# Cross-attention phase: ordering of the Activation engine's start-up work ahead of the score and softmax loop

A Trainium2 kernel in raw Bass, reviewed for correctness before it was run.

## The reference

~~~python
import numpy as np
import jax
import jax.numpy as jnp
def _softmax(x, axis=-1):
    return jax.nn.softmax(x, axis=axis)
def _gelu(x):
    return jax.nn.gelu(x, approximate=True)
def _silu(x):
    return jax.nn.silu(x)
def _sigmoid(x):
    return jax.nn.sigmoid(x)
def _layernorm(x, axis=-1, eps=1e-05):
    m = jnp.mean(x, axis=axis, keepdims=True)
    v = jnp.var(x, axis=axis, keepdims=True)
    return (x - m) / jnp.sqrt(v + eps)
def _scatter_add(tgt, idx, src, axis=0):
    return tgt.at[idx].add(src)
def _segment_sum(src, seg, n):
    return jax.ops.segment_sum(src, seg, n)
kernel_name = 'mk_decoder_preln_d1_seqx_r4_eaccfa'
def setup_inputs(seed: int=0):
    np.random.seed(seed)
    _w = jnp.asarray
    def _rec_inputs():
        import jax
        import jax.numpy as jnp
        _rk = jax.random.key(seed)
        x = 7.22e-05 + 1 * jax.random.normal(jax.random.fold_in(_rk, 1), (4, 512, 512), jnp.float32)
        _lenS = 512 - jax.random.randint(jax.random.fold_in(_rk, 7), (4,), 0, max(1, 512 // 4) + 1, jnp.int32)
        _lenS2 = 1024 - jax.random.randint(jax.random.fold_in(_rk, 8), (4,), 0, max(1, 1024 // 4) + 1, jnp.int32)
        _ctx_2048P = jax.random.normal(jax.random.fold_in(_rk, 11), (4, 16, 512), jnp.float32)
        _ctx_2048c = jax.random.dirichlet(jax.random.fold_in(_rk, 511), 0.3 * jnp.ones((16,), jnp.float32), (4, 1024))
        _ctx_2048t = jnp.einsum('bsk,bkd->bsd', _ctx_2048c, _ctx_2048P)
        _ctx_2048t = _ctx_2048t * jax.lax.rsqrt(jnp.mean(jnp.square(_ctx_2048t)) + 1e-12) * 0.953939
        ctx_2048 = 4.13588e-05 + 0.999923 * (_ctx_2048t + 0.3 * jax.random.normal(jax.random.fold_in(_rk, 611), (4, 1024, 512), jnp.float32))
        _validS = jnp.arange(512)[None, :] < _lenS[:, None]
        _validS2 = jnp.arange(1024)[None, :] < _lenS2[:, None]
        _causal = jnp.tril(jnp.ones((512, 512), dtype=bool))
        mask_BxS2_bf1 = jnp.ones((4, 1024), dtype=bool)
        return (x, ctx_2048, mask_BxS2_bf1)
    x, ctx_2048, mask_BxS2_bf1 = _rec_inputs()
    def _L0_attn_setup():
        import jax, jax.numpy as jnp
        import numpy as np
        B, T, HID = (2, 512, 512)
        H, D, QC = (16, 128, 128)
        RD, THETA = (64, 10000.0)
        WIN = 128
        G, INTER = (4, 512)
        EPS = 1e-06
        def _rope_cache(t):
            inv = 1.0 / THETA ** (jnp.arange(0, RD, 2, dtype=jnp.float32) / RD)
            ang = jnp.arange(t, dtype=jnp.float32)[:, None] * inv[None, :]
            return (jnp.cos(ang), jnp.sin(ang))
        def _apply_partial_rope(x, cos, sin):
            x_rot, x_pass = (x[..., :RD], x[..., RD:])
            x1, x2 = (x_rot[..., :RD // 2], x_rot[..., RD // 2:])
            r1 = x1 * cos - x2 * sin
            r2 = x1 * sin + x2 * cos
            return jnp.concatenate([r1, r2, x_pass], axis=-1)
        def _rmsnorm(x, w):
            return x * jax.lax.rsqrt(jnp.mean(x * x, axis=-1, keepdims=True) + EPS) * w
        key = jax.random.key(seed)
        ks = jax.random.split(key, 10)
        s = 0.02
        return {'h': jax.random.normal(ks[0], (B, T, HID), jnp.float32), 'wq_comp': jax.random.normal(ks[1], (HID, QC), jnp.float32) * s, 'wq_up': jax.random.normal(ks[2], (QC, H * D), jnp.float32) * s, 'wk': jax.random.normal(ks[3], (HID, D), jnp.float32) * s, 'wv': jax.random.normal(ks[4], (HID, D), jnp.float32) * s, 'q_norm_w': jnp.ones((D,), jnp.float32), 'k_norm_w': jnp.ones((D,), jnp.float32), 'sink_logit': jnp.zeros((H,), jnp.float32), 'out_w1': jax.random.normal(ks[5], (G, H // G * D, INTER), jnp.float32) * s, 'out_w2': jax.random.normal(ks[6], (G * INTER, HID), jnp.float32) * s}
    _L0_attn_all = _L0_attn_setup()
    _L0_attn_in = {k: v for k, v in _L0_attn_all.items() if k in ('wq_comp', 'wq_up', 'wk', 'wv', 'q_norm_w', 'k_norm_w', 'sink_logit', 'out_w1', 'out_w2')}
    del _L0_attn_all
    def _L0_xattn_setup():
        import jax, jax.numpy as jnp
        import numpy as np
        import math
        D_MODEL = 512
        N_Q_HEADS = 16
        N_KV_HEADS = 4
        HEAD_DIM = D_MODEL // N_Q_HEADS
        B = 4
        S = 256
        def _alibi_slopes(num_heads):
            n = 2 ** int(math.floor(math.log2(num_heads)))
            m0 = 2.0 ** (-8.0 / n)
            return m0 ** jnp.arange(1, n + 1, dtype=jnp.float32)
        key = jax.random.key(seed)
        ks = jax.random.split(key, 8)
        xavier = lambda k, fi, fo: jax.random.normal(k, (fi, fo), jnp.float32) * math.sqrt(2.0 / (fi + fo))
        return {'query': jax.random.normal(ks[0], (B, S, D_MODEL), jnp.float32), 'key': jax.random.normal(ks[1], (B, S, D_MODEL), jnp.float32), 'value': jax.random.normal(ks[2], (B, S, D_MODEL), jnp.float32), 'mask': jnp.ones((B, S), dtype=bool), 'Wq': xavier(ks[3], D_MODEL, N_Q_HEADS * HEAD_DIM), 'Wk': xavier(ks[4], D_MODEL, N_KV_HEADS * HEAD_DIM), 'Wv': xavier(ks[5], D_MODEL, N_KV_HEADS * HEAD_DIM), 'Wo': xavier(ks[6], D_MODEL, D_MODEL)}
    _L0_xattn_all = _L0_xattn_setup()
    _L0_xattn_in = {k: v for k, v in _L0_xattn_all.items() if k in ('Wq', 'Wk', 'Wv', 'Wo')}
    del _L0_xattn_all
    def _L0_ffn_setup():
        import jax, jax.numpy as jnp
        import numpy as np
        ACT_BITS = 8
        EPS = 1e-05
        def act_quant(x, bits=ACT_BITS):
            qb = float(2 ** (bits - 1))
            scale = qb / jnp.clip(jnp.max(jnp.abs(x), axis=-1, keepdims=True), EPS)
            xq = jnp.clip(jnp.round(x * scale), -qb, qb - 1) / scale
            return x + jax.lax.stop_gradient(xq - x)
        def weight_quant(w):
            scale = 1.0 / jnp.clip(jnp.mean(jnp.abs(w)), EPS)
            wq = jnp.clip(jnp.round(w * scale), -1.0, 1.0) / scale
            return w + jax.lax.stop_gradient(wq - w)
        def fwht(x):
            shape = x.shape
            n = shape[-1]
            x = x.reshape(-1, n)
            h = 1
            while h < n:
                x = x.reshape(-1, n // (2 * h), 2, h)
                a, b = (x[..., 0, :], x[..., 1, :])
                x = jnp.stack([a + b, a - b], axis=-2).reshape(-1, n)
                h *= 2
            return (x * (1.0 / np.sqrt(n)).astype(np.float32)).reshape(shape)
        def bitlinear(x, w):
            return jnp.einsum('bsh,oh->bso', act_quant(x), weight_quant(w))
        def h_bitlinear(x, w):
            return jnp.einsum('bsh,oh->bso', act_quant(fwht(x)), weight_quant(w))
        key = jax.random.key(seed)
        k1, k2, k3, k4 = jax.random.split(key, 4)
        H, I = (512, 2048)
        B, S = (4, 512)
        std_in = 1.0 / np.sqrt(H)
        std_mid = 1.0 / np.sqrt(I)
        return {'x': jax.random.normal(k1, (B, S, H), dtype=jnp.float32), 'w_gate': jax.random.normal(k2, (I, H), dtype=jnp.float32) * std_in, 'w_up': jax.random.normal(k3, (I, H), dtype=jnp.float32) * std_in, 'w_down': jax.random.normal(k4, (H, I), dtype=jnp.float32) * std_mid}
    _L0_ffn_all = _L0_ffn_setup()
    _L0_ffn_in = {k: v for k, v in _L0_ffn_all.items() if k in ('w_gate', 'w_up', 'w_down')}
    del _L0_ffn_all
    return {'x': x, 'ctx_2048': ctx_2048, 'mask_BxS2_bf1': mask_BxS2_bf1, 'L0_attn_wq_comp': _L0_attn_in['wq_comp'], 'L0_attn_wq_up': _L0_attn_in['wq_up'], 'L0_attn_wk': _L0_attn_in['wk'], 'L0_attn_wv': _L0_attn_in['wv'], 'L0_attn_q_norm_w': _L0_attn_in['q_norm_w'], 'L0_attn_k_norm_w': _L0_attn_in['k_norm_w'], 'L0_attn_sink_logit': _L0_attn_in['sink_logit'], 'L0_attn_out_w1': _L0_attn_in['out_w1'], 'L0_attn_out_w2': _L0_attn_in['out_w2'], 'L0_xattn_Wq': _L0_xattn_in['Wq'], 'L0_xattn_Wk': _L0_xattn_in['Wk'], 'L0_xattn_Wv': _L0_xattn_in['Wv'], 'L0_xattn_Wo': _L0_xattn_in['Wo'], 'L0_ffn_w_gate': _L0_ffn_in['w_gate'], 'L0_ffn_w_up': _L0_ffn_in['w_up'], 'L0_ffn_w_down': _L0_ffn_in['w_down']}
def reference(x, ctx_2048, mask_BxS2_bf1, L0_attn_wq_comp, L0_attn_wq_up, L0_attn_wk, L0_attn_wv, L0_attn_q_norm_w, L0_attn_k_norm_w, L0_attn_sink_logit, L0_attn_out_w1, L0_attn_out_w2, L0_xattn_Wq, L0_xattn_Wk, L0_xattn_Wv, L0_xattn_Wo, L0_ffn_w_gate, L0_ffn_w_up, L0_ffn_w_down):
    import jax
    import jax.numpy as jnp
    def _L0_attn_ref(h, wq_comp, wq_up, wk, wv, q_norm_w, k_norm_w, sink_logit, out_w1, out_w2):
        import jax, jax.numpy as jnp
        import numpy as np
        B, T, HID = (2, 512, 512)
        H, D, QC = (16, 128, 128)
        RD, THETA = (64, 10000.0)
        WIN = 128
        G, INTER = (4, 512)
        EPS = 1e-06
        def _rope_cache(t):
            inv = 1.0 / THETA ** (jnp.arange(0, RD, 2, dtype=jnp.float32) / RD)
            ang = jnp.arange(t, dtype=jnp.float32)[:, None] * inv[None, :]
            return (jnp.cos(ang), jnp.sin(ang))
        def _apply_partial_rope(x, cos, sin):
            x_rot, x_pass = (x[..., :RD], x[..., RD:])
            x1, x2 = (x_rot[..., :RD // 2], x_rot[..., RD // 2:])
            r1 = x1 * cos - x2 * sin
            r2 = x1 * sin + x2 * cos
            return jnp.concatenate([r1, r2, x_pass], axis=-1)
        def _rmsnorm(x, w):
            return x * jax.lax.rsqrt(jnp.mean(x * x, axis=-1, keepdims=True) + EPS) * w
        b, t, _ = h.shape
        cos, sin = _rope_cache(t)
        q = h @ wq_comp @ wq_up
        q = q.reshape(b, t, H, D).transpose(0, 2, 1, 3)
        q = _rmsnorm(_apply_partial_rope(q, cos, sin), q_norm_w)
        k = _rmsnorm(_apply_partial_rope(h @ wk, cos, sin), k_norm_w)
        v = h @ wv
        i = jnp.arange(t)
        diff = i[:, None] - i[None, :]
        mask = (diff >= 0) & (diff < WIN)
        scale = 1.0 / jnp.sqrt(jnp.asarray(D, h.dtype))
        scores = jnp.einsum('bhtd,bsd->bhts', q, k) * scale
        scores = jnp.where(mask[None, None], scores, jnp.asarray(-1e+30, h.dtype))
        sink = jnp.broadcast_to(sink_logit[None, :, None, None], (b, H, t, 1))
        probs = jax.nn.softmax(jnp.concatenate([scores, sink], axis=-1), axis=-1)
        attn = jnp.einsum('bhts,bsd->bhtd', probs[..., :t], v)
        x = attn.transpose(0, 2, 1, 3).reshape(b, t, G, H // G * D)
        x = jnp.einsum('btgi,gio->btgo', x, out_w1).reshape(b, t, G * INTER)
        return x @ out_w2
    def _L0_xattn_ref(query, key, value, mask, Wq, Wk, Wv, Wo):
        import jax, jax.numpy as jnp
        import numpy as np
        import math
        D_MODEL = 512
        N_Q_HEADS = 16
        N_KV_HEADS = 4
        HEAD_DIM = D_MODEL // N_Q_HEADS
        B = 4
        S = 256
        def _alibi_slopes(num_heads):
            n = 2 ** int(math.floor(math.log2(num_heads)))
            m0 = 2.0 ** (-8.0 / n)
            return m0 ** jnp.arange(1, n + 1, dtype=jnp.float32)
        b, q_len, d = query.shape
        kv_len = key.shape[1]
        G = N_KV_HEADS
        Hpg = N_Q_HEADS // G
        dh = HEAD_DIM
        Q = (query @ Wq).reshape(b, q_len, G, Hpg, dh)
        K = (key @ Wk).reshape(b, kv_len, G, dh)
        V = (value @ Wv).reshape(b, kv_len, G, dh)
        Q = Q / math.sqrt(dh)
        scores = jnp.einsum('bqghd,bkgd->bghqk', Q, K)
        rel = jnp.arange(kv_len, dtype=jnp.float32)[None, :] - jnp.arange(q_len, dtype=jnp.float32)[:, None]
        m = _alibi_slopes(N_Q_HEADS).reshape(1, G, Hpg, 1, 1)
        scores = scores + m * rel[None, None, None]
        neg = jnp.finfo(scores.dtype).min
        scores = jnp.where(mask[:, None, None, None, :], scores, neg)
        w = jax.nn.softmax(scores, axis=-1)
        out = jnp.einsum('bghqk,bkgd->bqghd', w, V)
        out = out.reshape(b, q_len, G * Hpg * dh)
        return out @ Wo
    def _L0_ffn_ref(x, w_gate, w_up, w_down):
        import jax, jax.numpy as jnp
        import numpy as np
        ACT_BITS = 8
        EPS = 1e-05
        def act_quant(x, bits=ACT_BITS):
            qb = float(2 ** (bits - 1))
            scale = qb / jnp.clip(jnp.max(jnp.abs(x), axis=-1, keepdims=True), EPS)
            xq = jnp.clip(jnp.round(x * scale), -qb, qb - 1) / scale
            return x + jax.lax.stop_gradient(xq - x)
        def weight_quant(w):
            scale = 1.0 / jnp.clip(jnp.mean(jnp.abs(w)), EPS)
            wq = jnp.clip(jnp.round(w * scale), -1.0, 1.0) / scale
            return w + jax.lax.stop_gradient(wq - w)
        def fwht(x):
            shape = x.shape
            n = shape[-1]
            x = x.reshape(-1, n)
            h = 1
            while h < n:
                x = x.reshape(-1, n // (2 * h), 2, h)
                a, b = (x[..., 0, :], x[..., 1, :])
                x = jnp.stack([a + b, a - b], axis=-2).reshape(-1, n)
                h *= 2
            return (x * (1.0 / np.sqrt(n)).astype(np.float32)).reshape(shape)
        def bitlinear(x, w):
            return jnp.einsum('bsh,oh->bso', act_quant(x), weight_quant(w))
        def h_bitlinear(x, w):
            return jnp.einsum('bsh,oh->bso', act_quant(fwht(x)), weight_quant(w))
        gate = bitlinear(x, w_gate)
        up = bitlinear(x, w_up)
        intermediate = jax.nn.silu(gate) * up
        return h_bitlinear(intermediate, w_down)
    x = x + _L0_attn_ref(_layernorm(x, axis=-1), L0_attn_wq_comp, L0_attn_wq_up, L0_attn_wk, L0_attn_wv, L0_attn_q_norm_w, L0_attn_k_norm_w, L0_attn_sink_logit, L0_attn_out_w1, L0_attn_out_w2)
    x = x + _L0_xattn_ref(_layernorm(x, axis=-1), ctx_2048, ctx_2048, mask_BxS2_bf1, L0_xattn_Wq, L0_xattn_Wk, L0_xattn_Wv, L0_xattn_Wo)
    x = x + _L0_ffn_ref(_layernorm(x, axis=-1), L0_ffn_w_gate, L0_ffn_w_up, L0_ffn_w_down)
    return x
_drawn_inputs = setup_inputs
def setup_inputs(seed=0):
    import zlib
    import numpy as np
    out = dict(_drawn_inputs(seed))
    spreads = {'L0_attn_q_norm_w': (1.0, 0.6),
     'L0_attn_k_norm_w': (1.0, 0.6),
     'L0_attn_sink_logit': (0.0, 0.8)}
    factors = {}
    for name, (base, spread) in spreads.items():
        noise = np.random.default_rng([zlib.crc32(name.encode()), seed]).standard_normal(out[name].shape)
        drawn = base * np.exp(spread * noise) if base else spread * noise
        out[name] = jnp.asarray(drawn.astype(out[name].dtype))
    for name, factor in factors.items():
        out[name] = (out[name] * factor).astype(out[name].dtype)
    return out
~~~

## The kernel before

This version failed with a data race:

~~~text
RaceCondition: Single-core race (core 0)
WRITE(x_p) without proper synchronization with prior op READ(x_p) which is Activation instruction #803, but this WRITE is only synchronized with Activation instructions through #802.
Prior Instruction I-9886 : ACT Activation out=[dt.float32r@x_K_set+394240:[[4096, 4], [1, 3072]]] in=[dt.float32@x_p_set+393216:[[4096, 4], [0, 3], [1, 1024]], 0, 1, 0] func=ActivationFunctionType.Copy  update:S[x_k_rows_ready]++1
Current Instruction I-9889 : ACT Activation wait:S[x_valid_ready]>=1 out=[dt.float32@x_p_set:[[4096, 128], [1, 1024]]] in=[dt.float32@x_ps_b_set:[[1024, 128], [1, 1024]], 0, dt.float32@x_any_valid_set:[[2, 128], [1, 1]], 0] func=ActivationFunctionType.Exp  update:S[x_exp_ready]++1
~~~

Parts that the change does not touch are left out, as marked.

~~~python
import concourse.bass as bass
from concourse import mybir
from contextlib import ExitStack
F32 = mybir.dt.float32
F32R = mybir.dt.float32r
BF16 = mybir.dt.bfloat16
U8 = mybir.dt.uint8
ALU = mybir.AluOpType
ACT = mybir.ActivationFunctionType
AXX = mybir.AxisListType.X
P = 128
B, T, D = 4, 512, 512
DC = D // P
TILES = B * T // P
TPB = T // P
H1 = 16
G1 = 4
GROUPS = H1 // G1
STEPS = TILES * GROUPS
SPB = TPB * GROUPS
ROT = 64
EPS_RMS = 1e-6
EPS_LN = 1e-5
QSCALE = 32 ** -0.5
F = 2048
FFN_CHUNKS = 24
MAGIC = 1.5 * 2.0 ** 23
EPS_Q = 1e-5
BIG = 1e30
# ... lines 30 to 36 left out
class CrossFetch:
    def __init__(self, nc, stack, shared, ctx_t, wq, wk, wv):
        def sem(name):
            return stack.enter_context(nc.semaphore("x_" + name))
# ... lines 41 to 60 left out
def decoder_layer(nc, ins, out):
    x1 = nc.dram_tensor("x1_scratch", [B * T, D], F32, kind="Internal").ap()
    x2 = nc.dram_tensor("x2_scratch", [B * T, D], F32, kind="Internal").ap()
    ffn_quant = nc.dram_tensor("ffn_quant", [3, P, 8192], BF16, kind="Internal").ap()
    ffn_total = nc.dram_tensor("ffn_total", [3, P], F32, kind="Internal").ap()
    with ExitStack() as stack:
        shared = stack.enter_context(nc.sbuf_tensor("shared", [P, 9216], F32))
        ident = stack.enter_context(nc.sbuf_tensor("ident", [P, P], F32))
        ident_bf = stack.enter_context(nc.sbuf_tensor("ident_bf", [P, P], BF16))
        rows = stack.enter_context(nc.sbuf_tensor("rows", [P, 3, D], F32))
        x1_stored = [stack.enter_context(nc.semaphore(f"x1_stored{j}")) for j in range(2)]
        x2_stored = [stack.enter_context(nc.semaphore(f"x2_stored{j}")) for j in range(3)]
        w_mean = stack.enter_context(nc.sbuf_tensor("w_mean", [P, 3], F32))
        fetch = CrossFetch(nc, stack, shared, ins["ctx_2048"], ins["L0_xattn_Wq"], ins["L0_xattn_Wk"], ins["L0_xattn_Wv"])
        ffn_x = [shared[:, 8192 + j * D:8192 + (j + 1) * D] for j in range(2)]
        ffn_x_in = [stack.enter_context(nc.semaphore(f"ffn_x_in{j}")) for j in range(2)]
        ffn_in = [stack.enter_context(nc.semaphore(f"ffn_in{m}")) for m in range(3)]
# ... lines 78 to 87 left out
def phase_self_attention(nc, x_rows, x1_rows, wq_comp, wq_up, wk, wv, q_norm_w, k_norm_w, sink,
                         w1t, w2, c_rope, c_window, c_ident, shared, w_mean, ident, ident_bf, rows, x1_stored, ffn_w, ffn_quant, ffn_total, fetch):
    with ExitStack() as stack:
        def sb(name, shape, dt=F32):
            return stack.enter_context(nc.sbuf_tensor("a_" + name, shape, dt))
        def ps(name, shape=(P, 512)):
            return stack.enter_context(nc.psum_tensor("a_" + name, list(shape), F32))
        sems = []
        def sem(name):
            sems.append(stack.enter_context(nc.semaphore("a_" + name)))
# ... lines 98 to 205 left out
        CS = range(-9, STEPS + 3)
# ... lines 207 to 698 left out
HX, HPG, DH = 16, 4, 32
GX = HX // HPG
S = 1024
KB = S // P
MASKED = 2.0 ** 127
HEADS = B * HX
ROWS = 3 * DH
def phase_cross_attention(nc, x1_rows, x2_rows, ctx_t, mask, wo, c_slopes, c_slope_cols, c_key_rows, shared, ident, rows, x1_stored,
                          x2_stored, fetch, ffn_quant, ffn_in, ffn_x, ffn_x_in):
    with ExitStack() as stack:
        def sb(name, shape, dt=F32):
            return stack.enter_context(nc.sbuf_tensor("x_" + name, shape, dt))
        def ps(name, shape):
            return stack.enter_context(nc.psum_tensor("x_" + name, list(shape), F32))
        sems = []
        def sem(name):
            sems.append(stack.enter_context(nc.semaphore("x_" + name)))
# ... lines 716 to 734 left out
        Q = sb("Q", [P, HX, T], F32R)
        K = sb("K", [P, GX, S], F32R)
        V = sb("V", [P, 2, 6, GX, 3 * DH], F32R)
# ... lines 738 to 759 left out
        k_spread = [sem(f"k_spread{g}") for g in range(GX)]
        ones_ready, half_ready, q_rows_ready, k_rows_ready, mask_ready, valid_ready = (
            sem(n) for n in ("ones_ready", "half_ready", "q_rows_ready", "k_rows_ready", "mask_ready", "valid_ready"))
        stats_ready, mv_ready, var_ready, rstd_ready, bias_ready, h_ready = (
            sem(n) for n in ("stats_ready", "mv_ready", "var_ready", "rstd_ready", "bias_ready", "h_ready"))
# ... lines 765 to 776 left out
        UNITS = [(c, r) for c in range(-2, HEADS + 1) for r in range(4)]
        ORDER = (("Q", 2, 0), ("Q", 3, 0), ("K", 0, 1), ("K", 1, 1), ("V", 0, 1), ("out", 0, -1), ("out", 1, -1), ("out", 2, -1),
                 ("out", 3, -1), ("Q", 0, 1), ("V", 1, 1), ("Q", 1, 1))
        pieces, finished, finished_at = {}, [], {}
        for b in range(-1, B):
            jobs = [(name, i, b + later) for name, i, later in ORDER if 0 <= b + later < B]
            if b < 0:
                jobs = [("V", 0, 0)]
            if b == 0:
                jobs = [("V", 1, 0)] + jobs
            for n, job in enumerate(jobs):
                for k in range(4):
                    pieces[divmod(4 * HX * b + 5 * n + k if b >= 0 else k - 4, 4)] = job, k
                finished.append(job)
                finished_at[divmod(4 * HX * b + 5 * n + 3 if b >= 0 else -1, 4)] = job
        def norm_of(c, r):
            b, hh = divmod(c, HX)
            return (hh - 2, b + 1) if r == 3 and 0 <= c < HEADS and 2 <= hh < 6 and b + 1 < B else None
        def jobs_until(name, part, batch):
            return finished.index((name, part, batch)) + 1
        def unit_before(c, r):
            return (c, r - 1) if r else (c - 1, 3)
        def q_stage(g, b):
            return (p_hi[:, g, 0, :], p_lo[:, g, 0, :]) if b == 0 and g < 2 else (q_hi[:, :], q_lo[:, :])
        def scores_bank(n):
            return ps_b if n < 8 and n % 2 else ps_a
        def queries_spread(g, b):
            return 192 * (b + 1) - (48 if g == 0 else 0)
        def last_rows(i):
            return hT[:, 0, :] if i == 0 else x1t[:, (TPB * (B - 1) + i) % 3, :]
        stack.callback(clear_semaphores, nc, sems + fetch.sems + x1_stored)
        block = stack.enter_context(nc.Block())
        @block.sync
        def _(sp):
            def load_x1(b, i):
                sp.dma_start(xt[:, i, :], x1_rows[b * T + i * P:b * T + (i + 1) * P, :]).then_inc(x1_in[i], 16)
            def load_ctx(b, j):
                sp.dma_start(ctxT[:, j], ctx_t[b, :, j * 512:(j + 1) * 512].rearrange("(c p) n -> p c n", p=P))\
                    .then_inc(ctx_in[j], 16)
            def load_mask(b):
                sp.dma_start(mask_u8[:, :], mask[b:b + 1, :].broadcast_to([P, S])).then_inc(mask_in, 16)
            def load_residual(b, i):
                k = TPB * b + i
                if k >= 3:
                    sp.wait_ge(x2_stored[k % 3], 16 * (k // 3))
                sp.dma_start(x1t[:, k % 3, :], x1_rows[k * P:(k + 1) * P, :]).then_inc(res_in[k % 3], 16)
            def store_x2(b, i):
                k = TPB * b + i
                sp.wait_ge(job_read, jobs_until("out", i, b))
                sp.dma_start(x2_rows[k * P:(k + 1) * P, :], x1t[:, k % 3, :]).then_inc(x2_stored[k % 3], 16)
            def spread_keys(b, g):
                if b:
                    sp.wait_ge(job_read, jobs_until("K", 1, b))
                    sp.wait_ge(b_ready, 4 * (HX * (b - 1) + HPG * (g + 1)))
                else:
                    sp.wait_ge(first_k_lo_ready, 2)
                    sp.wait_ge(k_rows_ready, 2 if g else 1)
                sp.wait_ge(mask_ready, 2 * (b + 1))
                rows = slice(g * DH, (g + 1) * DH)
                sp.dma_start(K[0:DH, g, :].bitcast(F32), k_hi[rows, :].bitcast(F32)).then_inc(k_spread[g], 16)
                sp.dma_start(K[DH:2 * DH, g, :].bitcast(F32), k_lo[rows, :].bitcast(F32)).then_inc(k_spread[g], 16)
                sp.dma_start(K[2 * DH:3 * DH, g, :].bitcast(F32), k_hi[rows, :].bitcast(F32)).then_inc(k_spread[g], 16)
                for j in range(2):
                    sp.dma_start(K[ROWS + 2:ROWS + 3, g, j * 512:(j + 1) * 512].bitcast(F32), mask_row[32 * j:32 * j + 1, :])\
                        .then_inc(k_spread[g], 16)
            def spread_queries(b, g):
                if b or g >= 2:
                    sp.wait_ge(job_read, jobs_until("Q", g, b))
                else:
                    sp.wait_ge(first_q_ready, g + 1)
                if b:
                    sp.wait_ge(b_ready, 4 * (HX * (b - 1) + HPG * (g + 1)))
                hi, lo = q_stage(g, b)
                for j in range(1 if b == g == 0 else 0, HPG):
                    rows = slice(j * DH, (j + 1) * DH)
                    sp.dma_start(Q[0:DH, HPG * g + j, :].bitcast(F32), hi[rows, :].bitcast(F32)).then_inc(q_spread[g], 16)
                    sp.dma_start(Q[DH:2 * DH, HPG * g + j, :].bitcast(F32), hi[rows, :].bitcast(F32)).then_inc(q_spread[g], 16)
                    sp.dma_start(Q[2 * DH:3 * DH, HPG * g + j, :].bitcast(F32), lo[rows, :].bitcast(F32)).then_inc(q_spread[g], 16)
            load_mask(0)
            spread_keys(0, 0)
            spread_queries(0, 0)
            spread_keys(0, 1)
            spread_queries(0, 1)
            spread_keys(0, 2)
            spread_keys(0, 3)
            sp.dma_start(wo_sb[:, :, :], wo.rearrange("(c p) n -> p c n", p=P)).then_inc(wo_in, 16)
            for j in range(2):
                sp.wait_ge(x1_stored[j], 16 * (TILES // 2))
            sp.wait_ge(first_norm_made, TPB)
            for i in range(TPB):
                load_x1(1, i)
            sp.wait_ge(job_made, jobs_until("V", 1, 0))
            load_ctx(1, 0)
            load_ctx(1, 1)
            for b in range(B):
                if b:
                    spread_keys(b, 3)
                if b + 1 < B:
                    sp.wait_ge(valid_ready, b + 1)
                    sp.wait_ge(mask_ready, 2 * (b + 1))
                    load_mask(b + 1)
                if b:
                    for i in range(3):
                        load_residual(b - 1, i)
                spread_queries(b, 2)
                spread_queries(b, 3)
                if b + 1 < B:
                    spread_keys(b + 1, 0)
                    if b + 2 < B:
                        sp.wait_ge(norm_made, TPB * (b + 1))
                        for i in range(TPB):
                            load_x1(b + 2, i)
                if b:
                    store_x2(b - 1, 0)
                    load_residual(b - 1, 3)
                if b + 1 < B:
                    spread_keys(b + 1, 1)
                if b:
                    for i in range(1, TPB):
                        store_x2(b - 1, i)
                if b + 1 < B:
                    spread_queries(b + 1, 0)
                    spread_keys(b + 1, 2)
                    spread_queries(b + 1, 1)
                    if b + 2 < B:
                        sp.wait_ge(job_made, jobs_until("V", 1, b + 1))
                        load_ctx(b + 2, 0)
                        load_ctx(b + 2, 1)
            for m, job in enumerate((("V", 1, B - 1), ("Q", 3, B - 1))):
                sp.wait_ge(job_read, jobs_until(*job))
                sp.dma_start(shared[:, m * 4096:(m + 1) * 4096].bitcast(BF16), ffn_quant[m]).then_inc(ffn_in[m], 16)
            for i in range(2):
                sp.wait_ge(x2_stored[i], 16)
                sp.dma_start(ffn_x[i], x2_rows[i * P:(i + 1) * P, :]).then_inc(ffn_x_in[i], 16)
            for i in range(TPB):
                k = TPB * (B - 1) + i
                if i:
                    sp.wait_ge(x2_stored[k % 3], 16 * 4)
                sp.dma_start(last_rows(i), x1_rows[k * P:(k + 1) * P, :]).then_inc(res_in[k % 3] if i else last_in, 16)
            last = len(finished)
            for i in range(TPB):
                k = TPB * (B - 1) + i
                sp.wait_ge(job_read, last + i + 1)
                sp.dma_start(x2_rows[k * P:(k + 1) * P, :], last_rows(i)).then_inc(x2_stored[k % 3] if i else last_stored, 16)
            sp.wait_ge(last_stored, 16)
        @block.scalar
        def _(act):
            act.dma_start(slopes[ROWS:ROWS + 4, :], c_slopes).then_inc(rows_in, 16)
            act.dma_start(key_rows[ROWS:ROWS + 4, :], c_key_rows).then_inc(rows_in, 16)
            act.dma_start(slope_cols[:, :, :].rearrange("p h a -> p (h a)"), c_slope_cols.partition_broadcast(P)).then_inc(cols_in, 16)
            def normed(b, i):
                act.wait_ge(bias_ready, TPB * b + i + 1)
                act.activation(xt[:, i, :], xt[:, i, :], ACT.Identity, scale=ln_rstd[:, i:i + 1], bias=ln_bias[:, i:i + 1])\
                    .then_inc(h_ready, 1)
            def evacuate(name, i, b):
                act.wait_ge(job_made, jobs_until(name, i, b))
                if name == "K":
                    if i == 0:
                        for g in range(GX):
                            act.wait_ge(k_spread[g], 80 * b)
                    act.activation(k_hi[:, i * 512:(i + 1) * 512], ps_j[:, :], ACT.Copy).then_inc(job_hi_ready, 1)
                if name == "Q":
                    if b and i == 0:
                        act.wait_ge(q_spread[3], queries_spread(3, b - 1))
                    elif b or i == 3:
                        act.wait_ge(q_spread[i - 1], queries_spread(i - 1, b))
                    act.activation(q_hi[:, :], ps_j[:, :], ACT.Copy, scale=QSCALE).then_inc(job_hi_ready, 1)
                if name == "V":
                    if b >= 2:
                        act.wait_ge(pv_done, 4 * HX * (b - 1))
                    tiles = 4 if i == 0 else 2
                    act.activation(V[:, b % 2, 4 * i:4 * i + tiles, :, 0:DH],
                                   ps_j[:, 0:tiles * P].rearrange("p (t g d) -> p t g d", g=GX, d=DH), ACT.Copy)\
                        .then_inc(job_hi_ready, 1)
                    if i == 1:
                        act.activation(V32[:, b % 2, :, :, 0:DH], ps_j[:, 2 * P:].rearrange("p (t g d) -> p t g d", g=GX, d=DH),
                                       ACT.Copy).then_inc(job_hi_ready, 1)
            def first_k(i):
                act.wait_ge(first_k_made, i + 1)
                act.activation(k_hi[:, i * 512:(i + 1) * 512], ps_b[:, i, :], ACT.Copy).then_inc(first_k_hi_ready, 1)
            def key_rows_of(groups):
                act.activation(K[ROWS:ROWS + 4, groups, :], key_rows[ROWS:ROWS + 4, :].unsqueeze(1).broadcast_to(
                    [4, groups.stop - groups.start, S]), ACT.Copy).then_inc(k_rows_ready, 1)
            first_k(0)
            act.wait_ge(rows_in, 32)
            key_rows_of(slice(0, 1))
            for i in range(TPB):
                normed(0, i)
            first_k(1)
            for i in range(TPB):
                act.wait_ge(first_norm_made, i + 1)
                bank = (ps_a[:, 0, :], ps_a[:, 1, :], ps_o[0][:, :], ps_o[1][:, :])[i]
                act.activation(hT[:, :, i * P:(i + 1) * P], bank.rearrange("p (c n) -> p c n", c=DC), ACT.Copy)\
                    .then_inc(first_hT_ready, 1)
            for i in range(2):
                act.wait_ge(first_q_made, i + 1)
                bank = (ps_j[:, :], ps_x[:, :])[i]
                if i == 0:
                    act.activation(Q[0:DH, 0, :], bank[0:DH, :], ACT.Copy, scale=QSCALE).then_inc(head0_hi_ready, 1)
                    act.wait_ge(head0_hi_ready, 1)
                    act.activation(Q[DH:2 * DH, 0, :], Q[0:DH, 0, :].bitcast(F32), ACT.Copy).then_inc(head0_hi_ready, 1)
                    act.wait_ge(head0_lo_ready, 1)
                act.activation(q_stage(i, 0)[0], bank, ACT.Copy, scale=QSCALE).then_inc(first_q_hi_ready, 1)
            key_rows_of(slice(1, GX))
            for c, r in UNITS:
                v, b = 4 * c + r, c // HX
                work = 0 <= c < HEADS
                if work:
                    act.wait_ge(b_ready, v + 1)
                    if r == 0 and c % HX == 0:
                        act.wait_ge(valid_ready, b + 1)
                    if c and r < 3:
                        act.wait_ge(lo_ready, 3 * (c - 1) + r + 1)
                    if c and r == 3:
                        act.wait_ge(pv_done, 4 * c)
                    act.activation(p[:, r, :, :], ps_b[:, :, :], ACT.Exp, scale=any_valid[:, b % 2:b % 2 + 1]).then_inc(exp_ready, 1)
                done = finished_at.get(unit_before(c, r))
                if done and done[0] != "out":
                    evacuate(*done)
                if norm_of(*unit_before(c, r)):
                    i, later = norm_of(*unit_before(c, r))
                    act.wait_ge(norm_made, TPB * (later - 1) + i + 1)
                    act.activation(hT[:, :, i * P:(i + 1) * P], ps_x[:, :].rearrange("p (c n) -> p c n", c=DC), ACT.Copy)\
                        .then_inc(norm_read, 1)
                if r == 1 and norm_of(c, 3):
                    normed(norm_of(c, 3)[1], norm_of(c, 3)[0])
                if r == 3 and c >= 1:
                    k = c - 1
                    j, G = k % HPG, k // HPG
                    act.wait_ge(pv_done, 4 * c)
                    if k >= 1:
                        act.wait_ge(num_ready, k)
                    act.activation(pv_lo[0:DH, :], ps_o[k % 2][DH:2 * DH, :], ACT.Copy).then_inc(o_copied, 1)
                    if j == 0 and G >= 2:
                        act.wait_ge(aT_ready, G - 1)
                    act.activation(den[j * DH:(j + 1) * DH, G % 2, :], ps_o[k % 2][2 * DH:3 * DH, :], ACT.Copy).then_inc(o_copied, 1)
                if work and r < 3:
                    act.wait_ge(exp_ready, v + 1)
                    if c:
                        act.wait_ge(pv_done, v - 3)
                    elif r < 2:
                        act.wait_ge(q_spread[r], queries_spread(r, 0))
                    act.activation(p_hi[:, r], p[:, r], ACT.Copy).then_inc(hi_ready, 1)
        @block.vector
        def _(dve):
            dve.memset(half_neg[:, :], -0.5).then_inc(half_ready, 1)
            def statistics(b, i):
                k = TPB * b + i
                dve.wait_ge(x1_in[i], 16 * (b + 1))
                dve.bn_stats(out=stats[:, i, :], in_=xt[:, i, :]).then_inc(stats_ready, 1)
                dve.wait_ge(stats_ready, k + 1)
                dve.bn_aggr(out=mv[:, i, :], in_=stats[:, i, :]).then_inc(mv_ready, 1)
            def variances(b):
                dve.wait_ge(mv_ready, TPB * (b + 1))
                dve.tensor_scalar(ln_var[:, :], mv[:, :, 1], EPS_LN, None, ALU.add).then_inc(var_ready, 1)
            def biases(b):
                dve.wait_ge(rstd_ready, b + 1)
                for i in range(TPB):
                    dve.tensor_scalar(ln_bias[:, i:i + 1], mv[:, i, 0:1], ln_rstd[:, i:i + 1], -1.0, ALU.mult, ALU.mult)\
                        .then_inc(bias_ready, 1)
            def mask_to_row(b):
                dve.wait_ge(mask_in, 16 * (b + 1))
                if b:
                    for g in range(GX):
                        dve.wait_ge(k_spread[g], 80 * b)
                for j in range(2):
                    dve.tensor_scalar(mask_row[32 * j:32 * j + 1, :], mask_u8[32 * j:32 * j + 1, j * 512:(j + 1) * 512],
                                       MASKED, MASKED, ALU.mult, ALU.subtract).then_inc(mask_ready, 1)
            def valid(b):
                dve.wait_ge(mask_in, 16 * (b + 1))
                dve.tensor_reduce(out=any_valid[:, b % 2:b % 2 + 1], in_=mask_u8[:, :], axis=AXX, op=ALU.max).then_inc(valid_ready, 1)
            def evacuate(name, i, b):
                done = jobs_until(name, i, b)
                dve.wait_ge(job_made, done)
                if name == "K":
                    dve.wait_ge(job_hi_ready, highs_until[(name, i, b)])
                    cols = slice(i * 512, (i + 1) * 512)
                    dve.tensor_tensor(out=k_lo[:, cols], in0=ps_j[:, :], in1=k_hi[:, cols].bitcast(F32), op=ALU.subtract)\
                        .then_inc(job_read, 1)
                if name == "Q":
                    dve.wait_ge(job_hi_ready, highs_until[(name, i, b)])
                    dve.scalar_tensor_tensor(out=q_lo[:, :], in0=ps_j[:, :], scalar=QSCALE, in1=q_hi[:, :].bitcast(F32),
                                             op0=ALU.mult, op1=ALU.subtract).then_inc(job_read, 1)
                if name == "V":
                    dve.wait_ge(job_hi_ready, highs_until[(name, i, b)])
                    tiles = 4 if i == 0 else 2
                    at = V[:, b % 2, 4 * i:4 * i + tiles, :, :]
                    dve.tensor_tensor(out=at[:, :, :, DH:2 * DH],
                                      in0=ps_j[:, 0:tiles * P].rearrange("p (t g d) -> p t g d", g=GX, d=DH),
                                      in1=at[:, :, :, 0:DH].bitcast(F32), op=ALU.subtract).then_inc(job_read, 1)
                if name == "out":
                    residual(ps_j, TPB * b + i)
            def residual(bank, k):
                dve.wait_ge(res_in[k % 3], 16 * (k // 3 + 1))
                dve.tensor_tensor(out=x1t[:, k % 3, :], in0=bank[:, :], in1=x1t[:, k % 3, :], op=ALU.add).then_inc(job_read, 1)
            def last_residual(bank, i):
                k = TPB * (B - 1) + i
                if i:
                    dve.wait_ge(res_in[k % 3], 16 * 5)
                else:
                    dve.wait_ge(last_in, 16)
                dve.tensor_tensor(out=last_rows(i), in0=bank, in1=last_rows(i), op=ALU.add).then_inc(job_read, 1)
            def slope_columns(c):
                if c >= 2:
                    dve.wait_ge(max_made, c - 1)
                at = maxes[:, c % 2, :].rearrange("p (j a) -> p j a", a=32)
                dve.tensor_copy(at[:, :, 0:3], slope_cols[:, c % HX, 0:3].unsqueeze(1).broadcast_to([P, TPB, 3])).then_inc(slope_ready, 1)
            def numerator(k):
                j, G = k % HPG, k // HPG
                dve.wait_ge(o_copied, 2 * k + 2)
                if j == 0 and G >= 2:
                    dve.wait_ge(aT_ready, G - 1)
                dve.tensor_tensor(out=num[j * DH:(j + 1) * DH, G % 2, :], in0=ps_o[k % 2][0:DH, :], in1=pv_lo[0:DH, :], op=ALU.add)\
                    .then_inc(num_ready, 1)
            def inverse(G, k):
                if k == 0:
                    dve.wait_ge(o_copied, 2 * HPG * (G + 1))
                part = den[:, G % 2, k * P:(k + 1) * P]
                dve.reciprocal(part, part).then_inc(inv_ready, 1)
            highs, highs_until = 0, {}
            for done in finished:
                if done[0] in ("K", "Q", "V"):
                    highs += 2 if done[:2] == ("V", 1) else 1
                    highs_until[done] = highs
            def first_k(i):
                dve.wait_ge(first_k_made, i + 1)
                dve.wait_ge(first_k_hi_ready, i + 1)
                cols = slice(i * 512, (i + 1) * 512)
                dve.tensor_tensor(out=k_lo[:, cols], in0=ps_b[:, i, :], in1=k_hi[:, cols].bitcast(F32), op=ALU.subtract)\
                    .then_inc(first_k_lo_ready, 1)
            for i in range(TPB):
                statistics(0, i)
            variances(0)
            first_k(0)
            biases(0)
            mask_to_row(0)
            first_k(1)
            valid(0)
            dve.wait_ge(cols_in, 16)
            dve.wait_ge(ones_ready, 1)
            for c in range(2):
                slope_columns(c)
            dve.wait_ge(rows_in, 32)
            dve.tensor_copy(Q[ROWS:ROWS + 4, 0:HPG, :], slopes[ROWS:ROWS + 4, 0:HPG].unsqueeze(2).broadcast_to([4, HPG, T]))\
                .then_inc(q_rows_ready, 1)
            for i in range(2):
                hi, lo = q_stage(i, 0)
                bank = (ps_j[:, :], ps_x[:, :])[i]
                if i == 0:
                    dve.wait_ge(first_q_made, 1)
                    dve.wait_ge(head0_hi_ready, 1)
                    dve.scalar_tensor_tensor(out=Q[2 * DH:3 * DH, 0, :], in0=bank[0:DH, :], scalar=QSCALE, in1=Q[0:DH, 0, :].bitcast(F32),
                                             op0=ALU.mult, op1=ALU.subtract).then_inc(head0_lo_ready, 1)
                dve.wait_ge(first_q_hi_ready, i + 1)
                dve.scalar_tensor_tensor(out=lo, in0=bank, scalar=QSCALE, in1=hi.bitcast(F32), op0=ALU.mult, op1=ALU.subtract)\
                    .then_inc(first_q_ready, 1)
            for c, r in UNITS:
                b, hh = c // HX, c % HX
                if 0 <= c + 2 < HEADS:
                    h2, n = (c + 2) % HX, 4 * (c + 2) + r
                    dve.wait_ge(a_ready, n + 1)
                    if c >= 0 and r == 0:
                        dve.wait_ge(max_made, c + 1)
                    dve.tensor_reduce(out=maxes[:, c % 2, 32 * r + 3:32 * r + 4], in_=scores_bank(n)[:, :, :], axis=mybir.AxisListType.XY,
                                      op=ALU.max).then_inc(max_ready, 1)
                done = finished_at.get(unit_before(c, r))
                if done:
                    evacuate(*done)
                if r == 1 and c >= 2:
                    numerator(c - 2)
                if r == 2 and 0 <= c + 1 < HEADS:
                    dve.wait_ge(max_made, c + 2)
                    for j in range(TPB):
                        dve.tensor_copy(Q[ROWS:ROWS + 4, (c + 1) % HX, j * P:(j + 1) * P], ps_x[32 * j:32 * j + 4, 0:P])\
                            .then_inc(max_row_ready, 1)
                if r == 3 and 2 <= c + 3 < HEADS:
                    slope_columns(c + 3)
                if r == 3 and c >= 5:
                    inverse((c - 5) // HPG, (c - 5) % HPG)
                if 0 <= c < HEADS:
                    if b + 1 < B and hh == 0:
                        statistics(b + 1, r)
                    if b + 1 < B and (hh, r) == (1, 0):
                        variances(b + 1)
                    if b + 1 < B and (hh, r) == (1, 2):
                        biases(b + 1)
                    if b + 1 < B and (hh, r) == (2, 3):
                        mask_to_row(b + 1)
                    if b + 1 < B and (hh, r) == (15, 0):
                        valid(b + 1)
            numerator(HEADS - 1)
            for k in range(4):
                inverse(HEADS // HPG - 1, k)
            for i in range(TPB):
                dve.wait_ge(job_made, len(finished) + i + 1)
                last_residual((ps_j[:, :], ps_x[:, :], ps_a[:, 0, :], ps_a[:, 1, :])[i], i)
        @block.gpsimd
        def _(pool):
            def deviations(b):
                pool.wait_ge(var_ready, b + 1)
                pool.tensor_tensor(out=ln_rstd[:, :], in0=ln_var[:, :], in1=half_neg[:, :], op=ALU.pow).then_inc(rstd_ready, 1)
            def normalise(G):
                pool.wait_ge(num_ready, HPG * (G + 1))
                pool.wait_ge(inv_ready, 4 * (G + 1))
                if G >= GX + 1:
# ... lines 1182 to 1208 left out
        def _(pe):
# ... lines 1210 to 1343 left out
            for k in range(GX):
                G = GX * (B - 1) + k
# ... lines 1346 to 1350 left out
FC = F // P
QB = 128.0
HB = 256
XR = 7
NQ = TILES * 4
def phase_feed_forward(nc, x2_rows, out_rows, c_had, shared, ident, ident_bf, x2_stored, w_mean, ffn_quant, ffn_in, ffn_x, ffn_x_in):
    with ExitStack() as stack:
        def sb(name, shape, dt=F32):
            return stack.enter_context(nc.sbuf_tensor("f_" + name, shape, dt))
        def ps(name, shape, dt=F32):
            return stack.enter_context(nc.psum_tensor("f_" + name, list(shape), dt))
        sems = []
        def sem(name):
            sems.append(stack.enter_context(nc.semaphore("f_" + name)))
# ... lines 1365 to 1722 left out
def kernel(**inputs):
# ... lines 1724 to 1730 left out
    for name, a in {**inputs, **shape_constants()}.items():
# ... lines 1732 to 1734 left out
        ins[name] = nc.dram_tensor("in_" + name, a.shape, mybir.dt.from_np(a.dtype), kind="ExternalInput").ap()
    out = nc.dram_tensor("out", (B, T, D), F32, kind="ExternalOutput").ap()
# ... lines 1737 to 1740 left out
~~~

## The change

At the start of cross-attention the Activation engine copies the constant key rows into `K`, first for group 0 so that its scores can begin early, then for the other three groups after the first query blocks are evacuated. The constants are staged in storage that the softmax later uses for `p`. The change makes the Activation engine wait on `k_rows_ready` for both copies before it enters the `UNITS` loop, so the staged rows are consumed before the first `Exp` writes over them.

~~~diff
--- before.py
+++ after.py
@@ -977,8 +977,9 @@
                     act.activation(Q[DH:2 * DH, 0, :], Q[0:DH, 0, :].bitcast(F32), ACT.Copy).then_inc(head0_hi_ready, 1)
                     act.wait_ge(head0_lo_ready, 1)
                 act.activation(q_stage(i, 0)[0], bank, ACT.Copy, scale=QSCALE).then_inc(first_q_hi_ready, 1)
             key_rows_of(slice(1, GX))
+            act.wait_ge(k_rows_ready, 2)
             for c, r in UNITS:
                 v, b = 4 * c + r, c // HX
                 work = 0 <= c < HEADS
                 if work:
~~~

## The check

The check is the build for the chip, then a run in the instruction-level simulator with its race detector on. The run must end, and the outputs must be finite and agree with the reference within bounds. The ways it can end:

A. it passes
B. a data race: two accesses to the same memory (SBUF, PSUM or DRAM) that nothing orders, a PSUM bank conflict among them
C. a semaphore race: a wait that different increments can meet, or an increment or clear that is not ordered with a wait and can change what the wait sees
D. deadlock or hang: instructions wait on each other for ever, whether the build finds the cycle, the simulator stops, or the run times out
E. NaN or inf turns up in an output or on the way
F. wrong values: finite, but they differ from the reference by more than the check allows
G. a read of memory that was never written or still holds another tile's data, or an access out of bounds
H. the build refuses the kernel: no space, an operand or instruction that the hardware rules do not allow, or a check of the builder such as low-precision accumulation
I. the chip stops the program with an error

## The review, before the run

**The reported hazard.** The message shows `key_rows` to be the first 1024 elements of `p`, partitions 96 to 99. `key_rows_of(slice(1, GX))` reads them as Activation instruction #803. The next datapath instruction on that engine is the `Exp` of unit (0, 0), which writes `p[:, 0]`. Units with c = -2 and -1 give this engine nothing, because `finished_at` has its first entry at (-1, 3), which is consumed inside unit (0, 0) after the `Exp`.

The old waits were `b_ready` and `valid_ready`. PE can compute head 0 from K group 0 alone, and `spread_keys(0, 0)` needs only `k_rows_ready` 1. Nothing therefore carried #803's completion back.

**The new wait.** `k_rows_ready` is incremented once per `key_rows_of` call, and there are two calls, both on this engine. The value 2 is reached only when #803 completes. The Trainium skill's "PSUM — Partial Sum Buffer" page says an increment attached to an engine instruction fires on completion. The wait precedes every `Exp`, so the pair is ordered.

**Deadlock.** The wait depends only on an instruction already issued ahead of it on the same engine. The earlier run had already got past everything before it. SP waits for 1 and then 2 on the same semaphore, and waits do not consume the count.

**Semaphore race.** Both increments come in order from one engine. The semaphore is in `sems`, which is cleared after the block, so the extra wait sits inside the block like the others.

**Other users of the same storage.** `key_rows` was loaded by DMA, and `act.wait_ge(rows_in, 32)` covers both loads. The read span ends at 1024 elements, so `p[:, 1]` to `p[:, 3]` are not touched by it.

The first queries are staged in `p_hi[:, g, 0, :]` and `p_lo[:, g, 0, :]`. At c = 0 the writer of `p_hi[:, r]` waits on `q_spread[r]`:
- Group 0 sends 3 heads × 3 DMAs × 16 = 144, which matches `192 - 48`.
- Group 1 sends 12 × 16 = 192, which also matches.
- The `p_lo` writer is in omitted code. If it waits on `hi_ready`, it inherits this order.

**Reuse of `p` over trips.** For c ≥ 1 and r < 3 the `Exp` waits for `lo_ready` 3(c-1)+r+1, the count for the previous head's same slice. For r = 3 it waits for `pv_done` 4c. `p_hi` waits for `pv_done` v-3 = 4(c-1)+r+1. All are the right counts.

**K rows.** Each group gets 5 DMAs, so 80 per batch, matching `80 * b`. The mask row overwrites row 98 of `K` only after `k_rows_ready` reaches 1 for group 0 and 2 for the others. Groups 1 to 3 cannot be signalled to PE before #803 is done.

**Later staging.** `q_hi` is first used by Q 2 of batch 0 and needs no wait. Q 3 waits for `q_spread[2]` 192, and Q 0 of batch 1 waits for `q_spread[3]` 192. Q 1 of batch 1 waits for `q_spread[0]` 336 = 144 + 192. `k_hi` and `mask_row` wait for `k_spread` at 80b.

**Values and build.** No data operand, shape or dtype changes. One more wait uses no SBUF or PSUM, and existing waits such as `act.wait_ge(head0_hi_ready, 1)` already have the same same-engine form.

**Least trust.** The allocations in lines 738 to 759 and the GpSimd prologue are omitted. Ahead of the `UNITS` loop DVE fills the slope rows of `Q` only for `0:HPG`, so the remaining heads are likely filled there in omitted code. If `slopes` also lives in `p`, a read of it could still be unordered with an early `Exp`. The message proves aliasing for `key_rows` only, and `slopes` is small enough to have its own tensor. The simulation also stopped at the first race, so most of the loop and the feed-forward phase were not exercised by that run. The visible counts there close.

Chances: A 0.71, B 0.16, C 0.02, D 0.03, E 0.01, F 0.04, G 0.01, H 0.01, I 0.01.

Forecast: A

## The result

The version deadlocked.

~~~text
DeadlockException: Deadlock detected!
simulate(): machine quiescent with 13 timeline(s) still parked — deadlock:
  core 0 I-11800: parked on SemWait { wait: SyncWait { sync_type: semaphore, id: 255, ant_name: Some("x_a_ready"), wait_mode: sem_ge_imm, wait_value: Some(21), wait_reg: None }, receive_overhead_ns: 11 }
  core 0 I-13196: parked on SemWait { wait: SyncWait { sync_type: semaphore, id: 204, ant_name: Some("x_hi_ready"), wait_mode: sem_ge_imm, wait_value: Some(10), wait_reg: None }, receive_overhead_ns: 8 }
  core 0 I-14064: parked on DeviceAcquire { device: Engine { engine: PE, component: WAIT_STAGE }, role: OTHER, parts: DeviceParts { mask: 65535, mode: 0 } }
  core 0 I-14064: parked on SemWait { wait: SyncWait { sync_type: semaphore, id: 250, ant_name: Some("x_job_made"), wait_mode: sem_ge_imm, wait_value: Some(4), wait_reg: None }, receive_overhead_ns: 29 }
  core 0 I-14065: parked on DeviceAcquire { device: Engine { engine: PE, component: WAIT_STAGE }, role: OTHER, parts: DeviceParts { mask: 65535, mode: 0 } }
  core 0 I-14066: parked on DeviceAcquire { device: Engine { engine: PE, component: WAIT_STAGE }, role: OTHER, parts: DeviceParts { mask: 65535, mode: 0 } }
  core 0 I-14067: parked on DeviceAcquire { device: Engine { engine: PE, component: WAIT_STAGE }, role: OTHER, parts: DeviceParts { mask: 65535, mode: 0 } }
  core 0 I-14069: parked on DeviceAcquire { device: Engine { engine: PE, component: WAIT_STAGE }, role: OTHER, parts: DeviceParts { mask: 65535, mode: 0 } }
  core 0 I-9484: parked on SemWait { wait: SyncWait { sync_type: semaphore, id: 252, ant_name: Some("x_job_read"), wait_mode: sem_ge_imm, wait_value: Some(4), wait_reg: None }, receive_overhead_ns: 0 }
  core 0 I-9964: parked on SemWait { wait: SyncWait { sync_type: semaphore, id: 206, ant_name: Some("x_b_ready"), wait_mode: sem_ge_imm, wait_value: Some(13), wait_reg: None }, receive_overhead_ns: 4 }
  Core 0: PE waits for an instruction of its own.
  Core 0: PE is stuck at I-14064 (Matmult, kernel.py:1338): x_job_made (Sem250) is 3 and must be >= 4. PE I-14097 (Matmult, kernel.py:1224) would add 1, but comes 25 instructions after this wait, on the same engine; 40 more instructions would add to it.
  Core 0: DVE is stuck at I-11800 (EventSemaphore, just before kernel.py:1141): x_a_ready (Sem255) is 20 and must be >= 21. PE I-14074 (Matmult, kernel.py:1284) would add 1, but comes 8 instructions after I-14064, where PE is stuck; 235 more instructions would add to it.
[cut]
~~~

## The repair

A later version passed the same check. Against the failing version:

~~~diff
--- before.py
+++ after.py
@@ -772,32 +772,33 @@
             sem(n) for n in ("a_ready", "slope_ready", "max_ready", "max_made", "max_row_ready"))
         b_ready, exp_ready, hi_ready, lo_ready, pv_done = (
             sem(n) for n in ("b_ready", "exp_ready", "hi_ready", "lo_ready", "pv_done"))
         o_copied, num_ready, inv_ready, aT_ready = (
             sem(n) for n in ("o_copied", "num_ready", "inv_ready", "aT_ready"))
         UNITS = [(c, r) for c in range(-2, HEADS + 1) for r in range(4)]
         ORDER = (("Q", 2, 0), ("Q", 3, 0), ("K", 0, 1), ("K", 1, 1), ("V", 0, 1), ("out", 0, -1), ("out", 1, -1), ("out", 2, -1),
                  ("out", 3, -1), ("Q", 0, 1), ("V", 1, 1), ("Q", 1, 1))
         pieces, finished, finished_at = {}, [], {}
-        for b in range(-1, B):
-            jobs = [(name, i, b + later) for name, i, later in ORDER if 0 <= b + later < B]
-            if b < 0:
-                jobs = [("V", 0, 0)]
-            if b == 0:
-                jobs = [("V", 1, 0)] + jobs
-            for n, job in enumerate(jobs):
-                for k in range(4):
-                    pieces[divmod(4 * HX * b + 5 * n + k if b >= 0 else k - 4, 4)] = job, k
-                finished.append(job)
-                finished_at[divmod(4 * HX * b + 5 * n + 3 if b >= 0 else -1, 4)] = job
+        def add_job(u, job):
+            for k in range(4):
+                pieces[divmod(u + k, 4)] = job, k
+            finished.append(job)
+            finished_at[divmod(u + 3, 4)] = job
+        add_job(-4, ("V", 0, 0))
+        add_job(0, ("V", 1, 0))
+        for b in range(B):
+            for n, (name, i, later) in enumerate(ORDER):
+                if 0 <= b + later < B:
+                    add_job(4 * HX * b + 5 * (n + 1 if b == 0 and n < 5 else n), (name, i, b + later))
         def norm_of(c, r):
             b, hh = divmod(c, HX)
-            return (hh - 2, b + 1) if r == 3 and 0 <= c < HEADS and 2 <= hh < 6 and b + 1 < B else None
+            i = hh - (2 if b else 3)
+            return (i, b + 1) if r == 3 and 0 <= c < HEADS and 0 <= i < TPB and b + 1 < B else None
         def jobs_until(name, part, batch):
             return finished.index((name, part, batch)) + 1
         def unit_before(c, r):
             return (c, r - 1) if r else (c - 1, 3)
         def q_stage(g, b):
             return (p_hi[:, g, 0, :], p_lo[:, g, 0, :]) if b == 0 and g < 2 else (q_hi[:, :], q_lo[:, :])
         def scores_bank(n):
             return ps_b if n < 8 and n % 2 else ps_a
         def queries_spread(g, b):
~~~

## Why

**What was stuck.** PE is parked at I-14064, on `x_job_made` >= 4 with the count at 3. The tool says PE I-14097, 25 instructions later on the same engine, would add the next 1. In code order the waiter comes first and the increment second, both in PE's stream, so the wait can never end.

**Which job is the fourth.** For batch 0 the failing code has `jobs = [("V", 1, 0)] + jobs`, and job n takes units `5 * n + k`. The order in `finished` is V 0 0 (1), V 1 0 (2), Q 2 0 (3), Q 3 0 (4). V 1 0 takes units 0 to 3, Q 2 0 takes 5 to 8, and Q 3 0 takes 10 to 13. Q 3 0 therefore ends at unit (3, 1). In later batches nothing is put in front: Q 3 takes offsets 5 to 8 and ends at hh = 2, r = 0.

**Where PE stood.** `x_a_ready` is 20. DVE waits for 21, which is n = 20: head 5, slice 0, needed in its unit (3, 0). ACT waits for `x_b_ready` 13, which is v = 12, also unit (3, 0). The instruction that would raise `a_ready` comes 8 instructions after I-14064. PE had thus issued head 4's scores and had not issued head 5's, which, if PE issues head c + 2 in unit c as DVE reads it, places it at the end of unit (2, 3).

**What sits there.** `norm_of(2, 3)` is (0, 1), because `2 <= hh < 6` and i = `hh - 2`. That is the turn of batch 1's tile 0, which ACT then copies into `hT` one unit later, waiting only on `norm_made`. Line 1338 is not printed. A wait for Q 3 of batch 0 fits there, since that job would still need the old `hT`. PE thus waits in unit (2, 3) for a job whose last piece it issues in unit (3, 1).

The other parked engines follow. DVE, ACT and the `x_hi_ready` waiter need head 3 or head 5 work from PE. SP's `x_job_read` >= 4 matches `spread_queries(0, 3)`.

**The edit under review.** `act.wait_ge(k_rows_ready, 2)` is not where anything is stuck. The reported race no longer stops the run, and ACT got to unit (3, 0). The schedule was the same in the version before; its run had stopped at the race.

**The repair.** The cure is `i = hh - (2 if b else 3)` with `0 <= i < TPB`. Batch 0's turns move from (2, 3)…(5, 3) to (3, 3)…(6, 3), units 15 to 27. The first now follows unit 13, where Q 3 0 ends. Batches 1 and 2 keep `hh - 2`; there unit offset 11 already follows offset 8. This reorders PE's stream and removes no wait, so it is a cure.

The `add_job` rewrite leaves batch 0's first six jobs at the same units (0, 5, 10, 15, 20, 25), so it does not cure this deadlock. It stops closing up the slots of skipped jobs. In batch 0, Q 0 1, V 1 1 and Q 1 1 move from 30, 35, 40 to 45, 50, 55.

In batch 3 the old code put out 0 of batch 2 at units 202 to 205. DVE issues the last `inverse` for group 11 only at (52, 3), unit 211. If the output matmuls wait on that group, this would have been a second wait of PE on itself. That is inferred from the printed loops; no run reached it.

**Not settled.** The text of lines 1224, 1284 and 1338 is not shown. Whether the `norm_of` line alone would pass is not run.

## On a chip

It would do harm: PE would sit at the wait until the execute times out. The Trainium skill's "TensorE: Matmul & The Clock Gate" page says matmuls start and complete in program order and only weight loads are pulled ahead, so the later matmul could not raise the count; its "Debugging Trainium Hangs" page names unsatisfiable semaphore waits as a cause of hangs.

## The review in hindsight

The review was right about the added line: it closes the reported race and cannot block. It was also right that most of the loop had not been exercised. It went wrong in resting on "The visible counts there close." For the loop's waits it compared values with totals that are eventually reached. Apart from the added wait, it did not check that the increments come earlier than the wait in the stream of the engine that makes them.

The job schedule was printed and, beyond its first entry at (-1, 3), was not laid out in units. Under "Later staging" the review took Q 2 and Q 3 of batch 0 as thresholds only.

Putting numbers in would have shown the trouble. `[("V", 1, 0)] + jobs` pushes Q 3 0 to units 10 to 13, while `norm_of` starts batch 1's turn at (2, 3), unit 11. ACT's copy into `hT` waits only on `norm_made` and comes at (3, 0), before Q 3 0 has ended. If the Q jobs read `hT`, as its fill by `first_hT_ready` suggests, and PE takes its turn in the unit that `norm_of` names, that order must be either an unprotected overwrite or a wait on PE for its own later work. The exact wait is in lines left out, so the letter could not be read off, but the conflict could. D was given 0.03, on the added wait alone.

## What to carry to other kernels

When an earlier run stopped at a race, whatever comes after that point is untested, so a fix that only adds a wait calls for a trace of the trips that follow. In a hand-made schedule, write down the unit of each producer and each consumer, and look hardest at the batch that has an extra or a missing job. A semaphore total that comes out right does not exclude deadlock: the increment must also precede the wait in the stream of any engine that does both.
